# A change to a kernel

A Trainium2 kernel in raw Bass. Each change is traced through the code before it is run; then its result is given, and at the end why.

## The kernel

This version passes the check below. Parts that the changes do not touch are left out, as marked.

~~~python
import concourse.bass as bass
from concourse import mybir
from contextlib import ExitStack
def flamingo_block(nc, io):
    fp32, bf16, i32 = mybir.dt.float32, mybir.dt.bfloat16, mybir.dt.int32
    ALU = mybir.AluOpType
    ACT = mybir.ActivationFunctionType
    AX = mybir.AxisListType
    B, S, D = io["x"].shape
    KEYS = io["ctx_1024"].shape[1]
    F = io["L0_ffn_W_fc"].shape[0]
    RANK = io["L0_ffn_A_fc"].shape[0]
    P = 128
    NH, HD = 16, D // 16
    HG = 4
    G = NH // HG
    QT = S // P
    KT = -(-KEYS // P)
    TAIL = KEYS - (KT - 1) * P
    BANK = 512
    HALF = (KEYS + 1) // 2
    PARTS = 3
    K_PART = [0, 1, 2, 0, 1, 0]
    Q_PART = [0, 0, 0, 1, 1, 2]
    TERMS = len(K_PART)
    TR = TERMS * HD
    XR = 2 * PARTS
    KR = XR + TR
    FC = F // P
    TOK = B * S
    QSCALE = float(HD) ** -0.5
    BIG = 3.0e38
    PLAIN_TOP = 1024.0
    EPS = 1e-5
    QMAX = 127.0
    MAGIC = 1.5 * 2.0 ** 23
    CHUNKS = 2 * QT * HG
    LEAD = 5
    O_STEP, OT_STEP, Y_STEP = 2, 5, 7
    LN_STEPS = (0, 2, 4, 6, 8, 12)
    MX_STEP = 10
    def key_rows(t):
        return P if t < KT - 1 else TAIL
    def settled(eng, sem_, value):
        eng.wait_ge(sem_, value)
        eng.sem_inc(passed, 1)
    def cuts(width):
        return [(a, min(a + BANK, width)) for a in range(0, width, BANK)]
    with ExitStack() as ctx:
        def sb(name, shape, dt):
            return ctx.enter_context(nc.sbuf_tensor(name, shape, dt))
        def sem(name):
            return ctx.enter_context(nc.semaphore(name))
        ps = ctx.enter_context(nc.psum_tensor("ps", [P, 8, BANK], fp32))
        def bank(n):
            return ps[:, n, :]
        k_op = sb("k_op", [P, G * HG * KEYS], bf16)
        q1_op = sb("q1_op", [P, G, HG, S], bf16)
        q2_op = sb("q2_op", [P, G, HG * S], bf16)
        v_in = sb("v_in", [P, KT, D], fp32)
        v_op = sb("v_op", [P, G, KT, HG, 32], fp32)
        mask_q = sb("mask_q", [P, QT, KEYS], fp32)
        maskT = sb("maskT", [P, KT, PARTS, S], bf16)
        x_all = sb("x_all", [P, QT + B * QT, D], fp32)
        x_sb = x_all[:, QT:, :]
        work = sb("work", [P, B * G * S], fp32)
        pt = sb("pt", [P, 4, HG * S], fp32)
        junk = sb("junk", [P, HALF], fp32)
        w_qkv = sb("w_qkv", [P, 3, D], fp32)
        b_qk = sb("b_qk", [P, 3], fp32)
        bv_all = sb("bv_all", [P, D], fp32)
        w_o = sb("w_o", [P, D], fp32)
        bo_all = sb("bo_all", [P, D], fp32)
# ... lines 74 to 155 left out
        k_scr = nc.dram_tensor("k_scr", [B, NH, PARTS, HD, KEYS], bf16, kind="Internal").ap()
        q_scr = nc.dram_tensor("q_scr", [NH, TERMS, HD, B * S], bf16, kind="Internal").ap()
        v_scr = nc.dram_tensor("v_scr", [B, KT, P, D], fp32, kind="Internal").ap()
# ... lines 159 to 202 left out
        v_op_set = sem("v_op_set")
# ... lines 204 to 226 left out
        inv_ready = sem("inv_ready")
        o_norm = sem("o_norm")
        oT_ps = sem("oT_ps")
        oT_ready = sem("oT_ready")
# ... lines 231 to 240 left out
        xT2_ps = sem("xT2_ps")
        xT2_sb = sem("xT2_sb")
        h_ps = sem("h_ps")
        h_sb = sem("h_sb")
        out_ps = sem("out_ps")
        out_ready = sem("out_ready")
        out_stored = [sem(f"out_stored{p}") for p in range(2)]
        block = ctx.enter_context(nc.Block())
        TT = (KT + 3) // 4
        CH = cuts(KEYS)
        def chunks_ahead(half):
            def pos(n):
                return CHUNKS * (n + 2 * LEAD) // (2 * KT)
            return range(pos(half), pos(half + 1))
        def tiles(ap, n_):
            return ap[:, QT * n_:QT * (n_ + 1), :] if isinstance(n_, int) else ap[:, bass.ds(QT * n_, QT), :]
        FIRST = CHUNKS * 2 * LEAD // (2 * KT)
        @block.sync
        def _(sp):
# ... lines 260 to 277 left out
            def load_ctx(b, p):
                full = (KT - 1) * P
                sp.dma_start(ctx_in[:, p, 0:KT - 1, :],
                             io["ctx_1024"][b, 0:full, :].rearrange("(t p) d -> p t d", p=P)).then_inc(ctx_loaded[p], 16)
                sp.dma_start(ctx_in[0:TAIL, p, KT - 1, :], io["ctx_1024"][b, full:KEYS, :]).then_inc(ctx_loaded[p], 16)
            def store_kv(b, p):
                for a in range(PARTS):
                    sp.dma_start(k_scr[b, :, a, :, :], k_pool[:, p, a, :]).then_inc(kv_stored[p], 16)
                sp.dma_start(v_scr[b, 0:KT - 1, :, :].rearrange("t p d -> p t d"), v_out[:, p, 0:KT - 1, :]).then_inc(kv_stored[p], 16)
                sp.dma_start(v_scr[b, KT - 1, 0:TAIL, :], v_out[0:TAIL, p, KT - 1, :]).then_inc(kv_stored[p], 16)
# ... lines 288 to 290 left out
            def zero_rows(g):
                sp.dma_start(kv_k[KR:P, g, :, :], zeros_src).then_inc(zeroed[g], 16)
            zeros_src = q1_op[KR:P, :, :, :].rearrange("r g h s -> r (g h s)")[:, 0:KEYS].unsqueeze(1).to_broadcast([P - KR, HG, KEYS])
            sp.wait_ge(ext_flag, 1)
            def first_rows(g):
                sp.dma_start(kv_k[0:XR, g, :, :], extf[:, :].unsqueeze(1).to_broadcast([XR, HG, KEYS])).then_inc(ext_out[g], 16)
# ... lines 297 to 299 left out
            def leave(b, p):
                settled(sp, k_split, b + 1 + 2)
                settled(sp, v_ev, TT * (b + 1) + 2)
                store_kv(b, p)
            with sp.Fori(0, B // 2 - 1) as i:
                for p in range(2):
                    settled(sp, ctxT_ps, TT * (2 * i + p + 1))
                    load_ctx(2 * i + p + 2, p)
                    leave(2 * i + p, p)
            for p in range(2):
                leave(B - 2 + p, p)
            def load_unit(b, g):
                h0 = HG * g
                for r0, np_ in ((0, 3), (3, 2), (5, 1)):
                    sp.dma_start(kv_k[XR + HD * r0:XR + HD * (r0 + np_), g, :, :],
                                 k_scr[b, h0:h0 + HG, 0:np_, :, :].rearrange("h a d k -> (a d) h k")).then_inc(kq_loaded[g], 16)
                src = q_scr[h0:h0 + HG, :, :, bass.ds(b * S, S)].rearrange("h t d s -> (t d) h s")
                sp.dma_start(q1_op[XR:KR, g, :, :], src).then_inc(kq_loaded[g], 16)
                sp.dma_start(q2_op[XR:KR, g, :].rearrange("r (h s) -> r h s", h=HG), src).then_inc(kq_loaded[g], 16)
            def load_v(b):
                sp.dma_start(v_in[:, 0:KT - 1, :], v_scr[b, 0:KT - 1, :, :].rearrange("t p d -> p t d")).then_inc(v_loaded, 16)
                sp.dma_start(v_in[0:TAIL, KT - 1, :], v_scr[b, KT - 1, 0:TAIL, :]).then_inc(v_loaded, 16)
            sp.wait_ge(kv_stored[0], 80 * 2)
            load_unit(0, 0)
            load_unit(0, 1)
            load_v(0)
            for p in range(2):
                sp.wait_ge(kv_stored[p], 80 * (B // 2 + 1))
            for g in range(2, G):
                zero_rows(g)
                first_rows(g)
                load_unit(0, g)
            sp.dma_start(wf_in.rearrange("p (c d) -> p c d", c=FC), io["L0_ffn_W_fc"].rearrange("(c p) d -> p c d", p=P)).then_inc(weights_loaded, 16)
            sp.dma_start(wp_in, io["L0_ffn_W_proj"]).then_inc(weights_loaded, 16)
            sp.dma_start(a_pj, io["L0_ffn_A_proj"]).then_inc(weights_loaded, 16)
            with sp.Fori(1, B) as i:
                for g in range(G):
                    if g == 2:
                        settled(sp, v_op_ready, G * i)
                        load_v(i)
                    settled(sp, o_done, G * i + g + 1)
                    load_unit(i, g)
            def store_out(b, p):
                sp.dma_start(io["out"][b].rearrange("(t p) d -> p t d", p=P), out_sb[:, p, :, :]).then_inc(out_stored[p], 16)
            with sp.Fori(0, B // 2) as i:
                for p in range(2):
                    settled(sp, out_ready, 2 * i + p + 1)
                    store_out(2 * i + p, p)
            for p in range(2):
                sp.wait_ge(out_stored[p], 16 * (B // 2 + 1))
        @block.gpsimd
        def _(pool):
            n = [0]
            def link(ins):
                n[0] += 1
                ins.then_inc(pool_chain, 1)
                pool.wait_ge(pool_chain, n[0])
            nc.gpsimd.memset(half_neg[:, :], -0.5)
            link(nc.gpsimd.memset(ident[:, :], 0.0))
            link(nc.gpsimd.affine_select(out=ident[:, :], in_=ident[:, :], compare_op=ALU.not_equal, fill=1.0,
                                         base=0, pattern=[[-1, P]], channel_multiplier=1))
            nc.gpsimd.tensor_copy(identb[:, :], ident[:, :]).then_inc(consts, 1)
            link(nc.gpsimd.memset(ones_m[:, :], 0.0))
            nc.gpsimd.memset(ones_m[0:PARTS, :], 1.0).then_inc(consts, 1)
            nc.gpsimd.memset(ones_f[:, :], 1.0).then_inc(consts, 1)
            nc.gpsimd.memset(ext[:, :], 1.0).then_inc(consts, 1)
            nc.gpsimd.memset(q1_op[:, :, :, :], 0.0).then_inc(consts, 1)
            link(nc.gpsimd.memset(q2_op[:, :, :], 0.0))
            nc.gpsimd.memset(q2_op[0:XR, :, :], 1.0).then_inc(consts, 1)
            pool.wait_ge(ln_ready, 1)
            link(nc.gpsimd.tensor_scalar(ln_var[:, :], ln_var[:, :], 1.0 / D, EPS, ALU.mult, ALU.add))
            nc.gpsimd.tensor_tensor(ln_rstd[:, :], ln_var[:, :], half_neg[:, :], ALU.pow).then_inc(rstd_ready, 1)
            for t0, t1 in ((0, KT - 1), (KT - 1, KT)):
                rows = P if t0 == 0 else TAIL
                full = mT_full[0:rows, t0 * S:t1 * S].rearrange("p (t s) -> p t s", s=S)
                res = mT_res[0:rows, t0 * S:t1 * S].rearrange("p (t s) -> p t s", s=S)
                if t0 == 0:
                    pool.wait_ge(mT_sb, KT)
                link(nc.gpsimd.tensor_copy(maskT[0:rows, t0:t1, 0, :], full))
# ... lines 379 to 396 left out
            def spread_v(b, g):
                src = v_in[:, :, HD * HG * g:HD * HG * (g + 1)].rearrange("p t (h d) -> p t h d", h=HG)
                nc.gpsimd.tensor_copy(v_op[:, g, 0:KT - 1, :, 0:HD], src[:, 0:KT - 1])
                nc.gpsimd.tensor_copy(v_op[0:TAIL, g, KT - 1, :, 0:HD], src[0:TAIL, KT - 1]).then_inc(v_op_ready, 1)
            def split_max(u, par):
                settled(pool, mx_ready, u + 1)
                nc.gpsimd.tensor_copy(mx_bf[:, par, :, 0], mx_neg[:, par, :]).then_inc(mx_split, 1)
                pool.wait_ge(mx_split, 4 * u + 1)
                nc.gpsimd.tensor_tensor(mx_res[:, par, :], mx_neg[:, par, :], mx_bf[:, par, :, 0], ALU.subtract).then_inc(mx_split, 1)
                settled(pool, mx_split, 4 * u + 2)
                nc.gpsimd.tensor_copy(mx_bf[:, par, :, 1], mx_res[:, par, :]).then_inc(mx_split, 1)
                pool.wait_ge(mx_split, 4 * u + 3)
                nc.gpsimd.tensor_tensor(mx_bf[:, par, :, 2], mx_res[:, par, :], mx_bf[:, par, :, 1], ALU.subtract).then_inc(mx_split, 1)
            def rstd(n_):
                settled(pool, var2, n_ + 1)
                nc.gpsimd.tensor_scalar(l_var[:, :], l_sum[:, :], 1.0 / D, EPS, ALU.mult, ALU.add).then_inc(rstd2, 1)
                pool.wait_ge(rstd2, 2 * n_ + 1)
                nc.gpsimd.tensor_tensor(l_rstd[:, :], l_var[:, :], half_neg[:, 0:QT], ALU.pow).then_inc(rstd2, 1)
                xm = tiles(x_all, n_)
                nc.gpsimd.tensor_tensor(xm, xm, b_pj[:, :].unsqueeze(1).to_broadcast([P, QT, D]), ALU.add).then_inc(x_out, 1)
            def unit(i, g, last):
                u = G * i + g
                if g == 1:
                    rstd(i)
                if last and g == G - 1:
                    return
                nxt = G * i + g + 1
                split_max(nxt, (g + 1) % 2)
                if g == G - 1:
                    pool.wait_ge(v_loaded, 32 * (i + 2))
                settled(pool, o_done, nxt + 1)
                spread_v(i + (g + 1) // G, (g + 1) % G)
            split_max(0, 0)
            pool.wait_ge(v_loaded, 32)
            spread_v(0, 0)
            with pool.Fori(0, B - 1) as i:
                for g in range(G):
                    unit(i, g, False)
# ... lines 435 to 438 left out
        def _(act):
# ... lines 440 to 466 left out
            act.wait_ge(mT_split, 4)
            with act.Fori(0, B // 2) as i:
                for p in range(2):
                    b = 2 * i + p
                    def take_ctx(c):
                        m = TT * b + c
                        lo, hi = CH[c]
                        act.wait_ge(v_ps, m + 1)
                        act.wait_ge(ctxT_ps, m + 1)
                        act.activation(ctxT[:, p, lo:hi], bank(c % 2)[:, 0:hi - lo], ACT.Copy).then_inc(ctxT_sb, 1)
                    def take_k(c):
                        m = TT * b + c
                        lo, hi = CH[c]
                        act.wait_ge(k_ps, m + 1)
                        act.activation(k_full[:, p, lo:hi], bank(2 + c % 2)[:, 0:hi - lo], ACT.Identity, bias=b_qk[:, 1:2])
                        act.activation(k_pool[:, p, 0, lo:hi], bank(2 + c % 2)[:, 0:hi - lo], ACT.Identity, bias=b_qk[:, 1:2]).then_inc(k_ev, 1)
# ... lines 483 to 489 left out
            def take_max(u, g):
                act.wait_ge(mxT_ps, u + 1)
                act.activation(q2_op[0:PARTS, g, :], bank(6 + g % 2)[:, :].bitcast(bf16)[0:PARTS, :], ACT.Copy).then_inc(mxT_sb, 1)
            def unit(i, g, last):
                for t in range(KT):
                    step = KT * (G * i + g) + t
                    r = key_rows(t)
                    slot = (KT * g + t) % 4
                    for h in range(2):
                        if h == 0:
                            act.wait_ge(pv_done, step + 1)
                        act.wait_ge(s2_ready, 2 * step + h + 1)
                        act.activation(pt[0:r, slot, h * BANK:(h + 1) * BANK], bank(4 + h)[0:r, :], ACT.Exp).then_inc(exp_done, 1)
                    if t == MX_STEP + 1 and not (last and g == G - 1):
                        take_max(G * i + g + 1, (g + 1) % G)
            take_max(0, 0)
            with act.Fori(0, B - 1) as i:
                for g in range(G):
                    unit(i, g, False)
            for g in range(G):
                unit(B - 1, g, True)
            act.wait_ge(pv_done, KT * G * B + 4)
            with act.Fori(0, B // 2) as i:
                for p in range(2):
                    for c in range(FC):
                        if c % 2 == 0:
                            act.wait_ge(h_ps, FC // 2 * (2 * i + p) + c // 2 + 1)
                        act.activation(hT[:, p, c, :], bank(2 * p + c // 2)[:, (c % 2) * S:(c % 2 + 1) * S], ACT.Gelu,
                                       bias=b_fc[:, c:c + 1]).then_inc(h_sb, 1)
        @block.vector
        def _(dve):
            n = [0]
            def link(ins):
                n[0] += 1
                ins.then_inc(dve_chain, 1)
                dve.wait_ge(dve_chain, n[0])
            for s_, d_ in ((ctxT_sb, 2), (k_ev, 2), (v_ps, 8), (v_ev, 2), (k_split, 2), (pv_done, 4), (o_done, 4),
                           (kv_stored[0], 80), (kv_stored[1], 80), (out_stored[0], 16), (out_stored[1], 16),
                           (o_norm, 1)):
                dve.sem_inc(s_, d_)
            def bc(ap):
                return ap.unsqueeze(2).to_broadcast([P, B * QT, D])
            dve.wait_ge(x_loaded, 16)
            link(nc.vector.reduce_sum(ln_sum[:, :], x_sb[:, :, :], AX.X))
            link(nc.vector.tensor_scalar(ln_mean[:, :], ln_sum[:, :], 1.0 / D, None, ALU.mult))
            link(nc.vector.tensor_tensor(qc[:, :, :], x_sb[:, :, :], bc(ln_mean[:, :]), ALU.subtract))
            link(nc.vector.tensor_tensor(qsq[:, :, :], qc[:, :, :], qc[:, :, :], ALU.mult))
            nc.vector.reduce_sum(ln_var[:, :], qsq[:, :, :], AX.X).then_inc(ln_ready, 1)
            dve.wait_ge(mask_loaded, 32)
            link(nc.vector.tensor_scalar(mask0[:, :], mask0[:, :], -BIG, BIG, ALU.max, ALU.min))
            nc.vector.tensor_scalar(mask_q[:, :, :], mask_q[:, :, :], -BIG, BIG, ALU.max, ALU.min).then_inc(clamp, 1)
            dve.wait_ge(rstd_ready, 1)
            nc.vector.tensor_tensor(qn[:, :, :], qc[:, :, :], bc(ln_rstd[:, :]), ALU.mult).then_inc(xn_ready, 1)
            link(nc.vector.tensor_copy(m0_hi[0:1, 0:KEYS], mask0[0:1, :]))
            link(nc.vector.tensor_tensor(m0_res[0:1, :], mask0[0:1, :], m0_hi[0:1, 0:KEYS], ALU.subtract))
            link(nc.vector.tensor_copy(m0_hi[0:1, KEYS:2 * KEYS], m0_res[0:1, :]))
            nc.vector.tensor_tensor(m0_hi[0:1, 2 * KEYS:3 * KEYS], m0_res[0:1, :], m0_hi[0:1, KEYS:2 * KEYS], ALU.subtract).then_inc(m0_split, 1)
            dve.wait_ge(clamp, 1)
            flat = qsq[:, :, :].rearrange("p t d -> p (t d)")
            for t in range(QT):
                link(nc.vector.tensor_tensor(flat[:, 0:KEYS], mask_q[:, t, :], mask0[:, :], ALU.not_equal))
                link(nc.vector.tensor_reduce(rng[:, t:t + 1], flat[:, 0:KEYS], AX.X, ALU.max))
            link(nc.vector.reduce_max(rng[:, 2:3], mask0[:, :], AX.X))
            link(nc.vector.tensor_scalar(rng[:, 3:4], rng[:, 2:3], PLAIN_TOP, None, ALU.is_gt))
            link(nc.vector.tensor_scalar(rng[:, 2:3], rng[:, 2:3], -PLAIN_TOP, None, ALU.is_lt))
            nc.vector.tensor_reduce(stat_m[:, :], rng[:, :], AX.X, ALU.max).then_inc(flag_part, 1)
            dve.wait_ge(flag_ps, 1)
            nc.vector.reduce_max(flag_t[:, :], bank(5)[0:1, 0:P], AX.X).then_inc(flag_row, 1)
            dve.wait_ge(flag_row, 1)
            nc.vector.tensor_copy(general_i[:, :], flag_t[:, :]).then_inc(flag_ready, 1)
            dve.wait_ge(flag_ps, 2)
# ... lines 561 to 573 left out
            ksub = sem("ksub")
            with dve.Fori(0, B // 2) as i:
                for p in range(2):
                    b = 2 * i + p
# ... lines 578 to 592 left out
            def chunk(i, g, c):
# ... lines 594 to 598 left out
                two = ps[:, 2 * half:2 * half + 2, :].rearrange("p a n -> p (a n)")
                settled(dve, s1_ready, pos + 1)
                nc.vector.tensor_tensor_reduce(out=two[:, 0:width], in0=two[:, 0:width],
                                               in1=mask_q[:, qh % QT, lo:lo + width], scale=1.0, scalar=-3.4e38,
# ... lines 603 to 608 left out
            def normalise(u, slot):
                turned = bank(6 + slot % 2)[:, S:2 * S].rearrange("p (t j r) -> p t j r", t=QT, j=HG)
                dve.wait_ge(o_norm, u + 1)
                settled(dve, o_turned, u + 1)
                nc.vector.reciprocal(o_inv[:, :, :], turned[:, :, :, HD]).then_inc(inv_ready, 1)
                dve.wait_ge(inv_ready, u + 1)
                nc.vector.tensor_tensor(o_q[:, :, HG * HD * slot:HG * HD * (slot + 1)].rearrange("p t (j d) -> p t j d", j=HG),
                                        turned[:, :, :, 0:HD], o_inv[:, :, :].unsqueeze(3).to_broadcast([P, QT, HG, HD]),
                                        ALU.mult).then_inc(o_norm, 1)
            def take_oT(n_):
                dve.wait_ge(oT_ps, n_ + 1)
                nc.vector.tensor_copy(oT, bank(7)[:, 0:S]).then_inc(oT_ready, 1)
            def take_y(n_):
                dve.wait_ge(y_ps, n_ + 1)
                nc.vector.scalar_tensor_tensor(out=tiles(x_all, n_), in0=bank(7)[:, S:S + QT * D].rearrange("p (t d) -> p t d", t=QT),
                                               scalar=tgates[:, 0:1], in1=tiles(x_all, n_),
                                               op0=ALU.mult, op1=ALU.add).then_inc(mid_ready, 1)
            def norm_step(n_, k):
                xm = tiles(x_all, n_)
                if k == 0:
                    settled(dve, mid_ready, n_ + 1)
                    nc.vector.reduce_sum(l_mean[:, :], xm, AX.X).then_inc(ln2, 1)
                elif k == 1:
                    dve.wait_ge(ln2, 4 * n_ + 1)
                    nc.vector.tensor_scalar(l_mean[:, :], l_mean[:, :], 1.0 / D, None, ALU.mult).then_inc(ln2, 1)
                elif k == 2:
                    dve.wait_ge(ln2, 4 * n_ + 2)
                    nc.vector.tensor_tensor(x_c, xm, l_mean[:, :].unsqueeze(2).to_broadcast([P, QT, D]), ALU.subtract).then_inc(ln2, 1)
                elif k == 3:
                    dve.wait_ge(ln2, 4 * n_ + 3)
                    nc.vector.tensor_tensor(x_q, x_c, x_c, ALU.mult).then_inc(ln2, 1)
                elif k == 4:
                    dve.wait_ge(ln2, 4 * n_ + 4)
                    nc.vector.reduce_sum(l_sum[:, :], x_q, AX.X).then_inc(var2, 1)
                else:
                    dve.wait_ge(rstd2, 2 * n_ + 2)
                    nc.vector.tensor_tensor(tiles(x_n, n_), x_c, l_rstd[:, :].unsqueeze(2).to_broadcast([P, QT, D]),
                                            ALU.mult).then_inc(xn2_ready, 1)
            def stage(b, p=None):
                p = b % 2 if p is None else p
                settled(dve, xn2_ready, b + 2)
                nc.vector.tensor_copy(x_nS[:, p, :, :], tiles(x_n, b + 1)).then_inc(stage_ready, 1)
            def take_x(b, p=None):
                p = b % 2 if p is None else p
                dve.wait_ge(xT2_ps, b + 1)
                nc.vector.tensor_copy(x_nT[:, p, :], bank(6)[:, 0:S]).then_inc(xT2_sb, 1)
            def finish(b, p=None, i=0):
                p = b % 2 if p is None else p
                i = b // 2 if isinstance(b, int) else i
                dve.wait_ge(out_stored[p], 16 * (i + 1))
                dve.wait_ge(x_out, b + 2)
                dve.wait_ge(out_ps, b + 1)
                nc.vector.scalar_tensor_tensor(out=out_sb[:, p, :, :], in0=bank(4 + p)[:, 0:QT * D].rearrange("p (t d) -> p t d", t=QT),
                                               scalar=tgates[:, 1:2], in1=tiles(x_all, b + 1),
                                               op0=ALU.mult, op1=ALU.add).then_inc(out_ready, 1)
            def quantise(k, w, r_):
                link(nc.vector.tensor_scalar(wf_a, w, inv_s[:, 2 + k:3 + k], MAGIC, ALU.mult, ALU.add))
                link(nc.vector.tensor_scalar(wf_b, wf_a, -MAGIC, -QMAX - 1.0, ALU.add, ALU.max))
                link(nc.vector.tensor_scalar(wf_a, wf_b, QMAX, inv_s[:, k:k + 1], ALU.min, ALU.mult))
                link(nc.vector.tensor_tensor(wf_b, wf_a, w, ALU.subtract))
                nc.vector.tensor_tensor(r_, wf_b, w, ALU.add).then_inc(wq_ready, 1)
                dve.wait_ge(wq_ready, 1 + k)
            def prepare(t):
                if t == 0:
                    dve.wait_ge(weights_loaded, 48)
                    link(nc.vector.tensor_reduce(stat[:, 0:1], wf_in, AX.X, ALU.max, apply_absolute_value=True))
                    nc.vector.tensor_reduce(stat[:, 1:2], wp_in, AX.X, ALU.max, apply_absolute_value=True).then_inc(stat_ready, 1)
                    dve.wait_ge(lora_ps, 1)
                    nc.vector.tensor_scalar(blT_fc, bank(0)[0:RANK, :], 2.0, None, ALU.mult).then_inc(lora_sb, 1)
                    dve.wait_ge(lora_ps, 2)
                    nc.vector.tensor_scalar(blT_pj[:, :], bank(1)[0:RANK, 0:D], 2.0, None, ALU.mult).then_inc(lora_sb, 1)
                    dve.wait_ge(stat_ps, 1)
                    link(nc.vector.reduce_max(stat_t[:, :], bank(2)[0:2, 0:P], AX.X))
                    nc.vector.tensor_scalar(stat_d[:, :], ident[0:2, 0:2], stat_t[:, 0:1], None, ALU.mult).then_inc(stat_diag, 1)
                if t == O_STEP + 2:
                    dve.wait_ge(stat_ps, 2)
                    link(nc.vector.tensor_copy(allstat[:, :], bank(2)[:, 0:2]))
                    link(nc.vector.tensor_scalar(inv_s[:, 0:2], allstat[:, :], 1.0 / QMAX, None, ALU.mult))
                    link(nc.vector.reciprocal(inv_s[:, 2:4], inv_s[:, 0:2]))
                    quantise(0, wf_in, wf_r)
                    quantise(1, wp_in, wp_r)
                    stage(0)
                    stage(1)
                    dve.wait_ge(weff_ps, 1)
                    nc.vector.tensor_copy(w_fcT[:, :], bank(0)).then_inc(weff_sb, 1)
                    dve.wait_ge(weff_ps, 2)
                    nc.vector.tensor_copy(w_pjT[:, :, :].rearrange("p c d -> p (c d)"), bank(1)).then_inc(weff_sb, 1)
                    take_x(0)
            def unit(i, g, last):
                u = G * i + g
                for t in range(KT):
                    for c in [*chunks_ahead(2 * t), *chunks_ahead(2 * t + 1)]:
                        ahead = g + 1 + c // CHUNKS
                        if not (last and ahead >= G):
                            chunk(i, ahead, c % CHUNKS)
                    if t == O_STEP + 1:
                        normalise(u, (g - 1) % G)
                    if g == 0 and t == OT_STEP + 1:
                        take_oT(i)
                    if g == 0 and t == Y_STEP + 1:
                        take_y(i)
                    if g == 1 and t in LN_STEPS:
                        norm_step(i, LN_STEPS.index(t))
                    if last and g == G - 1:
                        prepare(t)
                dve.wait_ge(pv_done, KT * (u + 1) + 4)
                nc.vector.tensor_copy(o_raw[:, g % 2, :], bank(6 + g % 2)[:, 0:S]).then_inc(o_done, 1)
            for c in range(CHUNKS):
                chunk(0, 0, c)
            for c in range(FIRST):
                chunk(0, 1, c)
            with dve.Fori(0, B - 1) as i:
                for g in range(G):
                    unit(i, g, False)
            for g in range(G):
                unit(B - 1, g, True)
            take_x(1)
            normalise(B * G, G - 1)
            stage(2)
            finish(0)
            take_oT(B)
            take_x(2)
            take_y(B)
            for k in range(5):
                norm_step(B, k)
            stage(3)
            finish(1)
            take_x(3)
            norm_step(B, 5)
            with dve.Fori(1, B // 2 - 1) as i:
                for p in range(2):
                    stage(2 * i + p + 2, p)
                    finish(2 * i + p, p, i)
                    take_x(2 * i + p + 2, p)
            for p in range(2):
                finish(B - 2 + p)
        @block.tensor
        def _(pe):
            pe.wait_ge(consts, 6)
            pe.wait_ge(xn_ready, 1)
            for c in range(4):
                for k in range(4):
                    m = nc.tensor.transpose(bank(c)[:, k * P:(k + 1) * P], qn[:, 4 * c + k, :], ident[:, :])
                m.then_inc(xnT_ps, 1)
            pe.wait_ge(proj_loaded, 96)
            for c in range(4):
                pe.wait_ge(xnT_sb, c + 1)
                nc.tensor.matmul(bank(c), w_qkv[:, 0, :], xnT[:, c * BANK:(c + 1) * BANK], start=True, stop=True).then_inc(q_ps, 1)
            pe.wait_ge(clamp, 1)
            for t in range(KT):
                r = key_rows(t)
                if t >= 2:
                    pe.wait_ge(mT_sb, t - 1)
                for k in range(QT):
                    m = nc.tensor.transpose(bank(4 + t % 2)[0:r, k * P:(k + 1) * P], mask_q[:, k, t * P:t * P + r], ident[:, :])
                m.then_inc(mT_ps, 1)
            pe.wait_ge(flag_part, 1)
            pe.wait_ge(mT_sb, KT)
            nc.tensor.transpose(bank(5)[0:1, 0:P], stat_m[:, :], ident[:, :]).then_inc(flag_ps, 1)
            pe.wait_ge(flag_row, 1)
            nc.tensor.matmul(bank(5)[:, 0:1], ones_f[0:1, :], flag_t[:, :], start=True, stop=True).then_inc(flag_ps, 1)
            pe.wait_ge(q_ev, 4)
            pe.wait_ge(flag_ready, 1)
            pe.wait_ge(ext_flag, 1)
            with pe.Fori(0, B // 2) as i:
                for p in range(2):
                    b = 2 * i + p
                    def turn(c):
                        pe.wait_ge(ctxT_sb, TT * b + c + 1)
                        for t in range(4 * c, min(4 * c + 4, KT)):
                            r = key_rows(t)
                            m = nc.tensor.transpose(bank(c % 2)[:, (t % 4) * P:(t % 4) * P + r], ctx_in[0:r, p, t, :], ident[0:r, 0:r])
                        m.then_inc(ctxT_ps, 1)
# ... lines 782 to 801 left out
            def chunk(i, g, c):
# ... lines 803 to 809 left out
                if c == 0:
                    pe.wait_ge(kq_loaded[slot], 80 * (i + g // G + 1))
                    pe.wait_ge(ext_out[slot], 16)
                    pe.wait_ge(zeroed[slot], 16)
                if not (isinstance(i, int) and pos < 2):
                    pe.wait_ge(s1_done, pos - 1)
                for k, (a, z) in enumerate(cuts(width)):
# ... lines 817 to 819 left out
            def turn_max(u, slot, batch):
                pe.wait_ge(mx_split, 4 * (u + 1))
                pe.wait_ge(o_norm, u + 1)
                if slot == 1:
                    pe.wait_ge(mid_ready, batch + 1)
                rows = bank(6 + slot % 2)[:, :].bitcast(bf16)
                for j in range(HG * QT):
                    m = nc.tensor.transpose(rows[0:PARTS, j * P:(j + 1) * P], mx_bf[:, slot % 2, j, :], identb[:, :])
                m.then_inc(mxT_ps, 1)
            def sweep2(i, g, t, arm):
# ... lines 830 to 834 left out
                for k in range(2):
                    if not (isinstance(i, int) and step == 0):
                        pe.wait_ge(exp_done, 2 * step + k - 1)
                    out = bank(4 + k)[0:r, :]
# ... lines 839 to 849 left out
                                             start=False, stop=True)
                    m.then_inc(s2_ready, 1)
            def multiply_v(i, g, t):
                step = KT * (G * i + g) + t
                r = key_rows(t)
                if t == 0:
                    pe.wait_ge(v_op_ready, G * i + g + 1)
                pe.wait_ge(exp_done, 2 * step + 2)
                for h in range(HG):
                    m = nc.tensor.matmul(bank(6 + g % 2)[32 * h:32 * h + 32, 0:S], v_op[0:r, g, t, h, :],
                                         pt[0:r, (KT * g + t) % 4, h * S:(h + 1) * S],
                                         start=(t == 0), stop=(t == KT - 1))
                m.then_inc(pv_done, 1)
            def turn_o(u, par):
                pe.wait_ge(o_done, u + 4)
                for t in range(QT):
                    m = nc.tensor.transpose(bank(6 + par)[:, S + t * P:S + (t + 1) * P], o_raw[:, par, t * P:(t + 1) * P], ident[:, :])
                m.then_inc(o_turned, 1)
            def turn_back(n_):
                pe.wait_ge(o_norm, G * n_ + 1 + 1)
                for t in range(QT):
                    m = nc.tensor.transpose(bank(7)[:, t * P:(t + 1) * P], o_q[:, t, :], ident[:, :])
                m.then_inc(oT_ps, 1)
            def project_o(n_):
                pe.wait_ge(oT_ready, n_ + 1)
                for t in range(QT):
                    m = nc.tensor.matmul(bank(7)[:, S + t * D:S + (t + 1) * D], oT[:, t * P:(t + 1) * P], w_o[:, :],
                                         start=True, stop=True)
                m.then_inc(y_ps, 1)
            def turn_x(b, p=None):
                p = b % 2 if p is None else p
                pe.wait_ge(stage_ready, b + 1)
                for t in range(QT):
                    m = nc.tensor.transpose(bank(6)[:, t * P:(t + 1) * P], x_nS[:, p, t, :], ident[:, :])
                m.then_inc(xT2_ps, 1)
            def widen(b, p=None):
                p = b % 2 if p is None else p
                pe.wait_ge(xT2_sb, b + 1)
                for c in range(FC):
                    m = nc.tensor.matmul(bank(2 * p + c // 2)[:, (c % 2) * S:(c % 2 + 1) * S], w_fcT[:, c * P:(c + 1) * P],
                                         x_nT[:, p, :], start=True, stop=True)
                    if c % 2:
                        m.then_inc(h_ps, 1)
            def narrow(b, p=None):
                p = b % 2 if p is None else p
                for t in range(QT):
                    for c in range(FC):
                        if t == 0:
                            pe.wait_ge(h_sb, FC * b + c + 1)
                        m = nc.tensor.matmul(bank(4 + p)[:, t * D:(t + 1) * D], hT[:, p, c, t * P:(t + 1) * P], w_pjT[:, c, :],
                                             start=(c == 0), stop=(c == FC - 1))
                m.then_inc(out_ps, 1)
            def prepare(t):
                if t == 0:
                    pe.wait_ge(s1_done, CHUNKS * G * B)
                    pe.wait_ge(ffn_loaded, 112)
                    for c in range(FC):
                        m = nc.tensor.transpose(bank(0)[0:RANK, c * P:(c + 1) * P], bl_fc[:, c, :], ident[:, :])
                    m.then_inc(lora_ps, 1)
                    nc.tensor.transpose(bank(1)[0:RANK, 0:P], bl_pj[:, :], ident[:, :]).then_inc(lora_ps, 1)
                    pe.wait_ge(stat_ready, 1)
                    nc.tensor.transpose(bank(2)[0:2, 0:P], stat[:, :], ident[:, :]).then_inc(stat_ps, 1)
                if t == O_STEP + 1:
                    pe.wait_ge(stat_diag, 1)
                    nc.tensor.matmul(bank(2)[:, 0:2], ones_f[0:2, :], stat_d[:, :], start=True, stop=True).then_inc(stat_ps, 1)
                if t == KT - 4:
                    pe.wait_ge(lora_sb, 2)
                    pe.wait_ge(wq_ready, 1)
                    for c in range(FC):
                        cs = slice(c * P, (c + 1) * P)
                        nc.tensor.matmul(bank(0)[:, cs], wf_r[:, cs], ident[:, :], start=True, stop=False)
                        m = nc.tensor.matmul(bank(0)[:, cs], a_fc[:, :], blT_fc[:, cs], start=False, stop=True)
                    m.then_inc(weff_ps, 1)
                if t == KT - 3:
                    pe.wait_ge(wq_ready, 2)
                    for c in range(FC):
                        cs = slice(c * P, (c + 1) * P)
                        nc.tensor.matmul(bank(1)[:, cs], wp_r[:, cs], ident[:, :], start=True, stop=False)
                        m = nc.tensor.matmul(bank(1)[:, cs], a_pj[:, cs], blT_pj[:, :], start=False, stop=True)
                    m.then_inc(weff_ps, 1)
                if t == KT - 2:
                    turn_x(0)
                if t == KT - 1:
                    pe.wait_ge(weff_sb, 2)
                    widen(0)
            def unit(i, g, last, arm):
                final = last and g == G - 1
                def ahead(half):
                    for c in chunks_ahead(half):
                        unit_ = g + 1 + c // CHUNKS
                        if not (last and unit_ >= G):
                            chunk(i, unit_, c % CHUNKS)
                for t in range(KT):
                    ahead(2 * t)
                    if t + 1 < KT:
                        sweep2(i, g, t + 1, arm)
                    elif not final:
                        sweep2(i, g + 1, 0, arm)
                    if t == O_STEP:
                        turn_o(G * i + g, (g - 1) % 2)
                    if g == 0 and t == OT_STEP:
                        turn_back(i)
                    if g == 0 and t == Y_STEP:
                        project_o(i)
                    if t == MX_STEP and not final:
                        turn_max(G * i + g + 1, (g + 1) % G, i)
                    ahead(2 * t + 1)
                    if final:
                        prepare(t)
                    multiply_v(i, g, t)
            def either(body):
                with pe.If(general != 0):
                    body("general")
                with pe.Else():
                    body("plain")
            pe.wait_ge(wo_loaded, 32)
            pe.wait_ge(work_set, 2)
            for c in range(CHUNKS):
                chunk(0, 0, c)
            for c in range(FIRST):
                chunk(0, 1, c)
            turn_max(0, 0, 0)
            either(lambda arm: sweep2(0, 0, 0, arm))
            with pe.Fori(0, B - 1) as i:
                either(lambda arm: [unit(i, g, False, arm) for g in range(G)])
            either(lambda arm: [unit(B - 1, g, True, arm) for g in range(G)])
            turn_x(1)
            turn_o(B * G, 1)
            widen(1)
            narrow(0)
            turn_back(B)
            turn_x(2)
            widen(2)
            project_o(B)
            narrow(1)
            turn_x(3)
            widen(3)
            with pe.Fori(1, B // 2 - 1) as i:
                for p in range(2):
                    narrow(2 * i + p, p)
                    turn_x(2 * i + p + 2, p)
                    widen(2 * i + p + 2, p)
            for p in range(2):
                narrow(B - 2 + p)
_INS = ['x', 'ctx_1024', 'mask_SxS2_fk0', 'g_xattn', 'g_ffn', 'L0_xattn_Wq', 'L0_xattn_bq', 'L0_xattn_Wk', 'L0_xattn_bk',
        'L0_xattn_Wv', 'L0_xattn_bv', 'L0_xattn_Wo', 'L0_xattn_bo', 'L0_ffn_W_fc', 'L0_ffn_b_fc', 'L0_ffn_A_fc',
        'L0_ffn_B_fc', 'L0_ffn_W_proj', 'L0_ffn_b_proj', 'L0_ffn_A_proj', 'L0_ffn_B_proj']
def kernel(**inputs):
    import numpy as _np
    import concourse.bacc as _bacc
    from concourse import mybir as _mybir
    from concourse.bass_utils import run_bass_kernel_spmd as _run
    nc = _bacc.Bacc("TRN2", target_bir_lowering=False, num_devices=1)
    arrays, io = {}, {}
    for name in _INS:
        a = _np.ascontiguousarray(inputs[name])
        arrays[f"in_{name}"] = a
        io[name] = nc.dram_tensor(f"in_{name}", a.shape, _mybir.dt.from_np(a.dtype), kind="ExternalInput").ap()
    shape = arrays["in_x"].shape
    io["out"] = nc.dram_tensor("out_0", shape, _mybir.dt.float32, kind="ExternalOutput").ap()
    flamingo_block(nc, io)
    r = _run(nc, [arrays], core_ids=[0])
    return r.results[0]["out_0"]
~~~

## The check

Each version is built for the chip and then run in the instruction-level simulator with its race detector on. The run must end, and the outputs must be finite and agree with the reference within bounds. A version can fail by a data race, a semaphore race, a deadlock, NaN or inf, wrong values, a read of memory that it has not written, or a refusal by the build. The simulator fills memory that was never written with NaN and refuses most reads of bytes that still belong to an earlier tile.

## Change 1, to the kernel above

~~~diff
--- before.py
+++ after.py
@@ -38,6 +38,7 @@
     LEAD = 5
     O_STEP, OT_STEP, Y_STEP = 2, 5, 7
     LN_STEPS = (0, 2, 4, 6, 8, 12)
+    PREPARE = 9
     MX_STEP = 10
     def key_rows(t):
         return P if t < KT - 1 else TAIL
@@ -669,7 +670,7 @@
                 nc.vector.tensor_tensor(r_, wf_b, w, ALU.add).then_inc(wq_ready, 1)
                 dve.wait_ge(wq_ready, 1 + k)
             def prepare(t):
-                if t == 0:
+                if t == PREPARE:
                     dve.wait_ge(weights_loaded, 48)
                     link(nc.vector.tensor_reduce(stat[:, 0:1], wf_in, AX.X, ALU.max, apply_absolute_value=True))
                     nc.vector.tensor_reduce(stat[:, 1:2], wp_in, AX.X, ALU.max, apply_absolute_value=True).then_inc(stat_ready, 1)
@@ -680,7 +681,7 @@
                     dve.wait_ge(stat_ps, 1)
                     link(nc.vector.reduce_max(stat_t[:, :], bank(2)[0:2, 0:P], AX.X))
                     nc.vector.tensor_scalar(stat_d[:, :], ident[0:2, 0:2], stat_t[:, 0:1], None, ALU.mult).then_inc(stat_diag, 1)
-                if t == O_STEP + 2:
+                if t == PREPARE + 3:
                     dve.wait_ge(stat_ps, 2)
                     link(nc.vector.tensor_copy(allstat[:, :], bank(2)[:, 0:2]))
                     link(nc.vector.tensor_scalar(inv_s[:, 0:2], allstat[:, :], 1.0 / QMAX, None, ALU.mult))
@@ -689,11 +690,14 @@
                     quantise(1, wp_in, wp_r)
                     stage(0)
                     stage(1)
+                if t == 2 * KT - 4:
                     dve.wait_ge(weff_ps, 1)
                     nc.vector.tensor_copy(w_fcT[:, :], bank(0)).then_inc(weff_sb, 1)
                     dve.wait_ge(weff_ps, 2)
                     nc.vector.tensor_copy(w_pjT[:, :, :].rearrange("p c d -> p (c d)"), bank(1)).then_inc(weff_sb, 1)
                     take_x(0)
+                    stage(2)
+                    take_x(1)
             def unit(i, g, last):
                 u = G * i + g
                 for t in range(KT):
@@ -709,8 +713,8 @@
                         take_y(i)
                     if g == 1 and t in LN_STEPS:
                         norm_step(i, LN_STEPS.index(t))
-                    if last and g == G - 1:
-                        prepare(t)
+                    if last and g >= G - 2:
+                        prepare(KT * (g - G + 2) + t)
                 dve.wait_ge(pv_done, KT * (u + 1) + 4)
                 nc.vector.tensor_copy(o_raw[:, g % 2, :], bank(6 + g % 2)[:, 0:S]).then_inc(o_done, 1)
             for c in range(CHUNKS):
@@ -722,26 +726,24 @@
                     unit(i, g, False)
             for g in range(G):
                 unit(B - 1, g, True)
-            take_x(1)
             normalise(B * G, G - 1)
-            stage(2)
-            finish(0)
             take_oT(B)
             take_x(2)
             take_y(B)
             for k in range(5):
                 norm_step(B, k)
             stage(3)
-            finish(1)
-            take_x(3)
+            finish(0)
             norm_step(B, 5)
-            with dve.Fori(1, B // 2 - 1) as i:
-                for p in range(2):
-                    stage(2 * i + p + 2, p)
-                    finish(2 * i + p, p, i)
-                    take_x(2 * i + p + 2, p)
-            for p in range(2):
-                finish(B - 2 + p)
+            with dve.Fori(0, B // 2 - 2) as i:
+                for k in (1, 2):
+                    b = 2 * i + k
+                    take_x(b + 2, k % 2)
+                    stage(b + 3, 1 - k % 2)
+                    finish(b, k % 2, i + k // 2)
+            take_x(B - 1)
+            for b in (B - 3, B - 2, B - 1):
+                finish(b)
         @block.tensor
         def _(pe):
             pe.wait_ge(consts, 6)
@@ -879,6 +881,8 @@
             def turn_x(b, p=None):
                 p = b % 2 if p is None else p
                 pe.wait_ge(stage_ready, b + 1)
+                if not (isinstance(b, int) and b == 0):
+                    pe.wait_ge(xT2_sb, b)
                 for t in range(QT):
                     m = nc.tensor.transpose(bank(6)[:, t * P:(t + 1) * P], x_nS[:, p, t, :], ident[:, :])
                 m.then_inc(xT2_ps, 1)
@@ -900,7 +904,7 @@
                                              start=(c == 0), stop=(c == FC - 1))
                 m.then_inc(out_ps, 1)
             def prepare(t):
-                if t == 0:
+                if t == PREPARE + 1:
                     pe.wait_ge(s1_done, CHUNKS * G * B)
                     pe.wait_ge(ffn_loaded, 112)
                     for c in range(FC):
@@ -909,10 +913,10 @@
                     nc.tensor.transpose(bank(1)[0:RANK, 0:P], bl_pj[:, :], ident[:, :]).then_inc(lora_ps, 1)
                     pe.wait_ge(stat_ready, 1)
                     nc.tensor.transpose(bank(2)[0:2, 0:P], stat[:, :], ident[:, :]).then_inc(stat_ps, 1)
-                if t == O_STEP + 1:
+                if t == PREPARE + 3:
                     pe.wait_ge(stat_diag, 1)
                     nc.tensor.matmul(bank(2)[:, 0:2], ones_f[0:2, :], stat_d[:, :], start=True, stop=True).then_inc(stat_ps, 1)
-                if t == KT - 4:
+                if t == KT + 6:
                     pe.wait_ge(lora_sb, 2)
                     pe.wait_ge(wq_ready, 1)
                     for c in range(FC):
@@ -920,16 +924,19 @@
                         nc.tensor.matmul(bank(0)[:, cs], wf_r[:, cs], ident[:, :], start=True, stop=False)
                         m = nc.tensor.matmul(bank(0)[:, cs], a_fc[:, :], blT_fc[:, cs], start=False, stop=True)
                     m.then_inc(weff_ps, 1)
-                if t == KT - 3:
+                if t == KT + 7:
                     pe.wait_ge(wq_ready, 2)
                     for c in range(FC):
                         cs = slice(c * P, (c + 1) * P)
                         nc.tensor.matmul(bank(1)[:, cs], wp_r[:, cs], ident[:, :], start=True, stop=False)
                         m = nc.tensor.matmul(bank(1)[:, cs], a_pj[:, cs], blT_pj[:, :], start=False, stop=True)
                     m.then_inc(weff_ps, 1)
-                if t == KT - 2:
+                if t == KT + 9:
+                    pe.wait_ge(o_norm, G * B + 1)
                     turn_x(0)
-                if t == KT - 1:
+                if t == KT + 11:
+                    turn_x(1)
+                if t == KT + 12:
                     pe.wait_ge(weff_sb, 2)
                     widen(0)
             def unit(i, g, last, arm):
@@ -954,8 +961,8 @@
                     if t == MX_STEP and not final:
                         turn_max(G * i + g + 1, (g + 1) % G, i)
                     ahead(2 * t + 1)
-                    if final:
-                        prepare(t)
+                    if last and g >= G - 2:
+                        prepare(KT * (g - G + 2) + t)
                     multiply_v(i, g, t)
             def either(body):
                 with pe.If(general != 0):
@@ -973,24 +980,24 @@
             with pe.Fori(0, B - 1) as i:
                 either(lambda arm: [unit(i, g, False, arm) for g in range(G)])
             either(lambda arm: [unit(B - 1, g, True, arm) for g in range(G)])
-            turn_x(1)
             turn_o(B * G, 1)
             widen(1)
-            narrow(0)
             turn_back(B)
             turn_x(2)
+            narrow(0)
+            project_o(B)
             widen(2)
-            project_o(B)
-            narrow(1)
-            turn_x(3)
-            widen(3)
-            with pe.Fori(1, B // 2 - 1) as i:
-                for p in range(2):
-                    narrow(2 * i + p, p)
-                    turn_x(2 * i + p + 2, p)
-                    widen(2 * i + p + 2, p)
-            for p in range(2):
-                narrow(B - 2 + p)
+            with pe.Fori(0, B // 2 - 2) as i:
+                for k in (1, 2):
+                    b = 2 * i + k
+                    turn_x(b + 2, k % 2)
+                    narrow(b, k % 2)
+                    widen(b + 2, k % 2)
+            turn_x(B - 1)
+            narrow(B - 3)
+            widen(B - 1)
+            narrow(B - 2)
+            narrow(B - 1)
 _INS = ['x', 'ctx_1024', 'mask_SxS2_fk0', 'g_xattn', 'g_ffn', 'L0_xattn_Wq', 'L0_xattn_bq', 'L0_xattn_Wk', 'L0_xattn_bk',
         'L0_xattn_Wv', 'L0_xattn_bv', 'L0_xattn_Wo', 'L0_xattn_bo', 'L0_ffn_W_fc', 'L0_ffn_b_fc', 'L0_ffn_A_fc',
         'L0_ffn_B_fc', 'L0_ffn_W_proj', 'L0_ffn_b_proj', 'L0_ffn_A_proj', 'L0_ffn_B_proj']
~~~

### Trace

1. Hunks in diff order.
 - `PREPARE = 9`: a new Python constant.
 - DVE `prepare`: the stat/lora part moves to index 9, the quantise/`stage(0)`/`stage(1)` part to 12, the weff copies plus `take_x(0)`, `stage(2)`, `take_x(1)` to `2*KT-4`. Banks 0, 1, 2, 6; `stat_*`, `lora_*`, `weff_*`, `stage_ready`, `xT2_*`.
 - DVE `unit`: `prepare` is indexed over the last two units.
 - DVE tail: `finish` trails; the loop runs b = 2i+1, 2i+2. Banks 4, 5, 6, 7; `out_ps`, `out_stored`, `x_nS`, `x_nT`.
 - PE `turn_x`: adds `wait_ge(xT2_sb, b)`.
 - PE `prepare`: indices 10, 12, KT+6, KT+7, KT+9 (new `o_norm` wait), KT+11, KT+12.
 - PE `unit`: the same two-unit indexing.
 - PE tail: new order of `turn_x`, `narrow`, `widen`.

2. Sizes. `qn[:, 4*c+k, :]` over 16 tiles, with `bank(c)` of 512 columns, fits QT=2, S=256, B=8, D=128, FC=4. `LN_STEPS` reaches 12, so KT is at least 13; with KT=13, index KT+12=25 is the last step of unit G-1 and 2*KT-4=22=KT+9. KEYS is not printed; a two-bank `HALF` and KT=13 are consistent.

3. Are banks 0 to 3 free at index 9? `pos(n) = 16*(n+10)//26`; pos(15)=15 and pos(16)=16, so chunk 15 of the final unit falls in half 15, t=7 of unit G-2. Later chunks of that unit are skipped by `last and ahead >= G`. PE index 10 also has `wait_ge(s1_done, CHUNKS*G*B)`. The chunk bodies are partly left out, but that count of 512 covers all 32 units. This closes.

4. Can DVE index 9 and PE index 10 block each other? DVE waits `lora_ps` and `stat_ps`. PE at t=10 of unit 2 first runs `turn_max(31, 3, 7)`: it needs `mx_split` 128, which Pool supplies after the t=7 maxima, and `o_norm` 32. `o_norm` starts at 1 and `normalise(30, ...)` at DVE t=3 makes it 32. Then `stat_ready` comes from DVE before its lora wait. No cycle. At index 12 PE waits `stat_diag` from DVE index 9, and DVE waits `stat_ps` 2 from PE index 12. Closed.

5. Is bank 6 safe for `turn_x(0)` at t=9 of unit 3? Unit 2 accumulated there, and DVE copied it before `o_done`; `turn_o(31, 0)` wrote columns S to 2S, read by `normalise(31, 2)` at t=3. The added `wait_ge(o_norm, G*B+1)` needs 33, which that normalise posts. Unit 3 accumulates in bank 7. Closed.

6. Is there a cycle at index 22? DVE waits `weff_ps` 1 and 2 (PE 19, 20), then `xT2_ps` 1 (PE 22), stages 2, then waits `xT2_ps` 2 (PE 24). PE 24 needs `xT2_sb` 1 and `stage_ready` 2, both already posted. `multiply_v` in between depends on ACT, not DVE. `stage(2)` overwrites `x_nS[0]` after `take_x(0)` saw turn 0 complete. `widen(0)` at 25 waits `weff_sb` 2, so banks 0 and 1 have been read. Closed. Whether views such as `wf_a` or `x_nS` overlay attention buffers lies in the left-out allocation lines; nothing is concluded.

7. Tail, batch counts. DVE finishes 0, then b=1,2 (i=0), 3,4 (i=1), then 5,6,7. Stages: 3, then 4 to 7. Takes: 2, then 3 to 6, then 7. PE narrows 0, 1 to 4, 5, 6, 7; turns 2, 3 to 6, 7; widens 1, 2, 3 to 6, 7. Parity: `stage(b+3, 1-k%2)` with b odd gives 0, right; `finish(b, k%2, i+k//2)` gives b//2. The numbers agree.

8. `hT` and banks 0 to 3: `widen(b)` follows `narrow(b-2)` on PE everywhere, `widen(7)` after `narrow(5)`, and `narrow(b-2)` has waited all four `h_sb` of that batch, so the Gelu reads are over. `x_nT[p]`: `take_x(b)` waits `turn_x(b)`, issued after `widen(b-2)`. MATMULs complete in program order, as the Trainium skill says on its TensorE page. Closed.

9. Bank 7 in the tail: `turn_back(B)` waits `o_norm` 34, from `normalise(32, 3)`; `project_o` waits `oT_ready`. DVE `take_y(B)` waits on PE passing `narrow(0)`, which needs only ACT. No cycle.

10. Banks 4 and 5: which line keeps `narrow(b)` from overwriting what `finish(b-2)` still reads? `narrow` itself waits only on `h_sb`. So the order must come from an earlier PE wait on a DVE increment that follows `finish(b-2)`, or through the ACT path (step 11).
 - narrow(2): `turn_x(4)` waits `stage_ready` 5, from `stage(4)`, after `finish(0)` in DVE order. Holds.
 - narrow(3): `turn_x(5)` waits `stage_ready` 6, from `stage(5)`, after `finish(1)`. Holds.
 - narrow(5): `turn_x(7)` waits `stage_ready` 8, from `stage(7)`, after `finish(3)`. Holds.
 - narrow(6): `widen(7)` waits `xT2_sb` 8, from `take_x(7)`, after `finish(4)`. Holds.
 - narrow(7): bank 5, read by `finish(5)`. The DVE order is `take_x(B - 1)` and then `for b in (B - 3, B - 2, B - 1): finish(b)`, so `finish(5)` comes after the last increment PE waits for. After `widen(7)` PE runs `narrow(6)` and `narrow(7)`, with `h_sb` up to 32 only.

11. Could the ACT path order it? `h_sb` 29 to 32 come from Gelu of batch 7, which waits `h_ps` 15 and 16 from `widen(7)`. ACT waits there on nothing that DVE posts after `take_x(7)`. `finish(5)` waits `out_ps` 6, posted by `narrow(5)`, and `out_stored[1]` 48, a store; neither holds PE back. The removed order had `finish(2*i+p)` before `take_x(2*i+p+2)`, so `widen(7)` implied `finish(5)`; the rewrite drops that link.

12. The two accesses are `nc.tensor.matmul(bank(4 + p)[:, t * D:(t + 1) * D], ...)` for b=7 and `in0=bank(4 + p)[:, 0:QT * D]` for b=5, the same 256 columns of bank 5. In time `finish(5)` will probably come first, since `narrow(6)` and the Gelus intervene, so values may well be right. But no semaphore states it, and the Trainium skill's PSUM page asks for guarding by bank and quadrant, since the hardware does not arbitrate.

13. Weighing: waits and counts elsewhere close, and no deadlock appears. The unordered write of `narrow(7)` over the bank read by `finish(5)` is present on every schedule as a missing order, which a race detector should report. The unseen overlays could add an earlier race of the same class. The forecast is a data race on PSUM bank 5.

Verdict before the run: it fails with a data race (chance of passing: 6 in 100).

### Result

The version failed with a data race.

~~~text
PsumBankConflict: PSUM bank conflict (core 0): PE WRITE(ps) and the earlier DVE READ(ps) both use PSUM bank 5, partitions 0-31, and nothing orders them: the earlier instruction is DVE instruction #1352 and engine PE is only synchronized with DVE instructions through #1351.
Prior Instruction I-2801 : DVE TensorScalarPtr wait:S[out_ps]>=6 out=[dt.float32@v_op_set+256:[[6656, 128], [1, 256]]] in=[dt.float32@ps_set+2560:[[4096, 128], [1, 256]], dt.float32@tgates_set+1:[[2, 128], [1, 1]], dt.float32@x_all_set+1536:[[2304, 128], [1, 256]]] op0=AluOpType.mult reverse0=False op1=AluOpType.add reverse1=False apply_transpose=False is_tensor_scalar_addr=False is_scalar_tensor_tensor=True is_tensor_tensor_scan=False negate_second_output=False  update:S[out_ready]++1
Current Instruction I-8570 :  PE Matmult wait:S[h_sb]>=29 out=[dt.float32@ps_set+2560:[[4096, 128], [1, 128]]] in=[dt.float32@w_pjT_set:[[512, 128], [1, 128]], dt.float32@pt_set+1024:[[4096, 128], [1, 128]]] start_tensor_calc=True stop_tensor_calc=False tile_size=(128, 128) tile_position=(0, 0) 
~~~

## Trying a fix

Steps 10 and 11 already found this. DVE instruction #1352, waiting `out_ps` >= 6, is `finish(5)`; the PE Matmult waiting `h_sb` >= 29 opens `narrow(7)` on bank 5. PE is synchronized only through #1351, so `finish(5)` must precede `take_x(7)`, whose increment `widen(7)` already awaits.

~~~diff
--- before.py
+++ after.py
@@ -742,6 +742,7 @@
                     stage(b + 3, 1 - k % 2)
                     finish(b, k % 2, i + k // 2)
+            finish(B - 3)
             take_x(B - 1)
-            for b in (B - 3, B - 2, B - 1):
+            for b in (B - 2, B - 1):
                 finish(b)
         @block.tensor
~~~

`widen(7)` waits for `xT2_sb` 8, now posted after `finish(5)`, so `narrow(7)` follows that read. No deadlock arises: `narrow(5)` precedes `widen(7)` on PE and supplies `out_ps` 6, while earlier stores supply `out_stored[1]` 48. No count changes, and `finish(4)` stays ahead. The remaining risk is a wrong output or a late conflict that this report hid; since the run came almost to its end, a pass is likely. Chance of passing: 93 in 100.

The patched version passed the check.

The run confirms that posting `xT2_sb` 8 after `finish(5)` closes the conflict; the patched version was not run on a chip. It cures the fault with slightly more order than needed: `widen(7)`, not only `narrow(7)`, now waits for `finish(5)`. One wording is off: "earlier stores supply `out_stored[1]` 48" omits the 16 of the initial `sem_inc`; the stores give 32.

## Why change 1 failed

The rule comes from the message and the Trainium skill's PSUM page: engines sharing a bank and quadrant need a semaphore, since the hardware does not arbitrate. Before the change that order was only implied, through the place of `finish` ahead of `take_x` in the DVE loop. A chip is exposed too: an overlap raises `PSUM_COLLISION` or spoils data. Whether it would overlap in practice is not run.

The trace in hindsight. Steps 10 and 11 decided the case, and they hold. Step 2 took KT = 13 as consistent; the message supports it, since the `v_op` row of 6656 equals 4·13·4·32. Step 6 left the overlays open. The message shows `out_sb` inside `v_op` and `hT` inside `pt`, and the run of the patched version reports no race over them in the simulator. Step 3 rested on the partly left-out chunk bodies. Step 12's remark that `finish(5)` would probably come first is a timing guess, not run on a chip. Step 10 skipped `narrow(4)`; it holds through `stage(6)`, which follows `finish(2)`.

To carry over. When a software-pipelined tail is reordered so that a consumer trails further behind, check for each PSUM bank's next writer, the last batches included, that its engine still waits, directly or through another engine, for the increment on the previous reader or on a later compute instruction of that reader's engine. An order that came only through another stage's semaphore can be lost when the stages are reordered.
